# A change to a kernel

A Trainium2 kernel in raw Bass. Each change is traced through the code before it is run; then its result is given, and at the end why.

## The inputs

From the reference program:

~~~python
kernel_name = 'mk_adj_resnorm_d2_adj_r2_be4c98'
~~~

The reference program's inputs, by name, type and shape:

~~~text
x: float32 [64, 128, 512]
adj: float32 [128, 128]
L0_gnn_bias: float32 [128]
L1_gnn_W_lang: float32 [512, 512]
L1_gnn_W_grav: float32 [512, 512]
L1_gnn_W_V: float32 [512, 512]
L1_gnn_W_O: float32 [512, 512]
L1_gnn_gate_logit: float32 []
L1_gnn_log_sigma: float32 []
~~~

## The kernel

This version passes the check below. Parts that the changes do not touch are left out, as marked.

~~~python
import math
from contextlib import ExitStack
import concourse.bass as bass
from concourse import mybir
F32 = mybir.dt.float32
F16 = mybir.dt.float16
BF16 = mybir.dt.bfloat16
I32 = mybir.dt.int32
ALU = mybir.AluOpType
ACT = mybir.ActivationFunctionType
AX = mybir.AxisListType
P = 128
EXPONENT = 0x7F800000
def wait(eng, sem, value):
    if not isinstance(value, int) or value > 0:
        eng.wait_ge(sem, value)
def build(nc, x, adj, bias, wlT, wgT, wv, woT, gate, log_sigma, out):
    B, L, NODES = x.shape
    assert L == P and NODES % P == 0
    KB = NODES // P
# ... lines 21 to 26 left out
    CB = 4
# ... lines 28 to 35 left out
    X_UP, W_UP, A_UP, H_UP, K_UP = 2.0 ** 13, 2.0 ** 14, 2.0 ** 12, 1.0, 2.0 ** 14
    XW_DOWN, U_DOWN, VO_DOWN, V_DOWN = 2.0 ** -17, 2.0 ** -8, 2.0 ** -22, 2.0 ** -8
    M_DOWN, HALF_DOWN = 2.0 ** -16, 2.0 ** -6
# ... lines 39 to 46 left out
    with ExitStack() as ctx:
# ... lines 48 to 53 left out
        bank = bank01 + [pair23[:, i, :] for i in range(2)]
# ... lines 55 to 57 left out
        ident = sb("ident", [P, P])
# ... lines 59 to 84 left out
        up = sb("up", [P, 8])
        col = sb("col", [P, 16])
        D_MAX, D_POW, D_INV, ALPHA_C, CAP_C, KAPPA, W_L, W_G, BETA_C, T0, T1, HK = range(12)
        c1 = lambda i: col[:, i:i + 1]
        deg_m, deg_t, deg_u, dinv, dinv_col = (sb(n, [P, KB]) for n in ("deg_m", "deg_t", "deg_u", "dinv", "dinv_col"))
# ... lines 90 to 107 left out
        KIB = 1024
        arena = sb("arena", [P, 198 * KIB // 4])
        def at(start, free, dt=F32):
            size = (2 if dt == F16 else 4)
            n = 1
            for d in free:
                n *= d
            flat = arena[:, start // 4:(start + n * size) // 4]
            if dt == F16:
                flat = flat.bitcast(F16)
            if len(free) == 1:
                return flat
            names = "abcd"[:len(free)]
            spec = f"p ({' '.join(names)}) -> p {' '.join(names)}"
            return flat.rearrange(spec, **dict(zip(names, free)))
        TILES = B * L // P
        xn_h = at(0, [TILES, NODES], F16)
        xn_l = at(64 * KIB, [TILES, NODES], F16)
# ... lines 126 to 129 left out
        ssum = [at((193 + 2 * i) * KIB - KIB // 2, [NODES]) for i in range(2)]
        w3_h = at(136 * KIB, [KB, NODES], F16)
        w3_l = at(140 * KIB, [KB, NODES], F16)
        UPPER = [d * KB - d * (d - 1) // 2 for d in range(KB)]
# ... lines 134 to 141 stand in the diff
        w_raw = [at(k * KIB, [KB, NODES]) for k in (160, 168, 128, 136)]
        first_x = at(128 * KIB, [GB, NODES])
# ... lines 144 to 151 stand in the diff
        vo_h = [at(k * KIB, [KB, NODES], F16) for k in (144, 152)]
        vo_l = [at(k * KIB, [KB, NODES], F16) for k in (148, 156)]
        vo_raw = at(120 * KIB, [KB, NODES])
        vo_squares = at(80 * KIB, [KB, NODES])
        dinv_rep = rinv_rep[:]
# ... lines 157 to 159 left out
        x_h = at(8 * KIB, [GB, NODES], F16)
        x_l = at(12 * KIB, [GB, NODES], F16)
        x_up = at(184 * KIB, [GB, NODES])
        xw_h = at(16 * KIB, [GB, KB, P], F16)
        xw_l = at(20 * KIB, [GB, KB, P], F16)
        y = at(24 * KIB, [GB, NODES])
        h = [at(32 * KIB, [GB, NODES]), at(40 * KIB, [GB, NODES])]
        hT = [at(k * KIB, [2 * KB, GB, P], F16) for k in (160, 48)]
        hT_h = [t[:, 0:KB, :, :] for t in hT]
        hT_l = [t[:, KB:, :, :] for t in hT]
        h_parts = at(168 * KIB, [GB, 2 * NODES], F16)
# ... lines 171 to 174 left out
        z_h = [at(56 * KIB, [KB, GB, P], F16), at(64 * KIB, [KB, GB, P], F16)]
        z_l = [at(60 * KIB, [KB, GB, P], F16), at(68 * KIB, [KB, GB, P], F16)]
        v_h = at(72 * KIB, [GB, NODES], F16)
        v_l = at(76 * KIB, [GB, NODES], F16)
# ... lines 179 to 182 left out
        k_parts = at(100 * KIB, [2 * GB, P], F16)
        kT = at(108 * KIB, [2 * GB, P], F16)
        kT_h, kT_l = kT[:, 0:GB, :], kT[:, GB:, :]
        half_h = [at(k * KIB, [GB, P], F16) for k in (110, 111)]
        half_l = [at(k * KIB, [GB, P], F16) for k in (112, 113)]
        names = """consts_made picks_made const_steps small_in
# ... lines 189 to 195 stand in the diff
            ln1_var ln1_log ln1_exp ln1_steps ln1_ready h_ready hh_ready hl_ready hT_in hT_ps hT_h_ready hT_l_ready
            zl_ps zl_h_ready zl_l_ready zg_ps zg_h_ready zg_l_ready
            gl_ps gg_ps half_l_ps half_g_ps half_l_h_ready half_g_h_ready half_l_l_ready half_g_l_ready nl_in nl_log nl_exp nl_steps r_ready dg_ready
            dev_ready rn_spread rm_ps sq_ps rn_out rn_in hk_ready e_ready graph_steps cf_steps cf_ready k_ready kg_ready cl_ready
# ... lines 200 to 214 left out
        def _(sp):
            for half in range(2):
                mine = slice(half * CL // 2, (half + 1) * CL // 2)
                sp.dma_start(xc[0][:, mine, :], x_chunk[0][:, mine, :]).then_inc(s["first_half"] if half == 0 else x_loaded[0], 16)
# ... lines 219 to 227 left out
            sp.dma_start(w_raw[1], wgT.rearrange("(k p) e -> p k e", p=P)).then_inc(s["w_in1"], 16)
            sp.wait_ge(s["ssum_ready"], NC)
            sp.dma_start(w_raw[0], wlT.rearrange("(k p) e -> p k e", p=P)).then_inc(s["w_in0"], 16)
            sp.wait_ge(s["xn_l_ready"], (NC - 3) * CL)
            sp.dma_start(w_raw[2], wv.rearrange("(k p) e -> p k e", p=P)).then_inc(s["w_in2"], 16)
            sp.wait_ge(s["xn_l_ready"], (NC - 2) * CL)
            sp.dma_start(w_raw[3], woT.rearrange("(k p) e -> p k e", p=P)).then_inc(s["w_in3"], 16)
            sp.wait_ge(s["w_l_ready"], 1)
# ... lines 236 to 241 stand in the diff
            def load_x(g, slot):
                before = g - 1
                items = before * GB
                sp.wait_ge(s["y_ready"], items)
# ... lines 246 to 248 left out
            def turn_k(g):
                sp.wait_ge(s["kT_l_ready"], g + 1)
                wait(sp, s["out_ps"], g * GB)
                sp.dma_start_transpose(kT, k_parts.rearrange("p b n -> p (b n)")).then_inc(s["kT_in"], 16)
            def turn_h(g, slot):
                items = g * GB - GB
                wait(sp, s["v_ps"], items)
# ... lines 256 to 288 left out
        def _(pool):
            cs = s["const_steps"]
            pool.memset(ident[:], 0.0).then_inc(cs, 1)
            pool.memset(item_of[:], 1.0).then_inc(cs, 1)
            pool.memset(ones[:], 1.0).then_inc(cs, 1)
# ... lines 294 to 302 stand in the diff
                               pattern=[[-1, P]], channel_multiplier=1).then_inc(s["consts_made"], 1)
            pool.iota(rank_i[:], [[1, 8 * ROUNDS]], channel_multiplier=0).then_inc(s["rank_made"], 1)
            pool.wait_ge(s["rank_made"], 1)
# ... lines 306 to 318 stand in the diff
                    pool.affine_select(out=mask[:], in_=adj_sb[:], compare_op=ALU.not_equal, fill=0.0, base=0,
                                       pattern=[[-1, P]], channel_multiplier=1).then_inc(s["consts_made"], 1)
                for t in range(CL):
                    pool.wait_ge(s["xn_h_ready"], c * CL + t + 1)
                    pool.tensor_tensor(xn_l[:, c * CL + t, :], xc[c % SLOTS][:, t, :], xn_h[:, c * CL + t, :],
                                       ALU.subtract).then_inc(s["xn_l_ready"], 1)
            def low(dst, raw, hi, pieces, done):
                n = dst.shape[1]
                for i in range(pieces):
                    mine = slice(i * n // pieces, (i + 1) * n // pieces)
                    last = pool.tensor_tensor(dst[:, mine, :], raw[:, mine, :], hi[:, mine, :], ALU.subtract)
                last.then_inc(done, 1)
            def blocks(m):
                return m.rearrange("p k (c n) -> p (k c) n", n=P)
            for i in range(2):
                pool.wait_ge(s["w_h_ready"], i + 1)
# ... lines 335 to 342 stand in the diff
            def upper_low(n, i):
                pool.wait_ge(s["w_h_ready"], 3 + n)
                pool.wait_ge(s["w_l_ready"], 2 + n)
                low(u_l[i], u_raw[i], u_h[i], BLOCKS // 2, s["w_l_ready"])
            def low_h(g, slot, b):
                pool.wait_ge(s["hh_ready"], g * GB - GB + (b + 1))
                pool.tensor_tensor(h_l[:, b, :], h[slot][:, b, :], h_h[:, b, :], ALU.subtract).then_inc(s["hl_ready"], 1)
            upper_low(1, 0)
            pool.wait_ge(s["w_h_ready"], 5)
            low(blocks(w3_l), blocks(vo_raw), blocks(w3_h), 8, s["w_l_ready"])
            def x_low(g, items):
                for b in items:
                    pool.wait_ge(s["x_up_ready"], g * GB - 2 * GB + (b + 1))
                    pool.wait_ge(s["x_h_ready"], g * GB + (b + 1))
                    low = pool.tensor_tensor(x_l[:, b, :], x_up[:, b, :], x_h[:, b, :], ALU.subtract)
# ... lines 358 to 372 left out
        def _(pe):
            pe.wait_ge(s["consts_made"], 1)
            def keep_warm(n):
                for i in range(n):
# ... lines 377 to 383 stand in the diff
                for k in range(KB):
                    mm = pe.matmul(bank[7][:, k * CB:(k + 1) * CB], ssum[slot][:, k * P:(k + 1) * P], item_of[:],
                                   start=True, stop=True)
                mm.then_inc(s["nrm_ps"], 1)
            def spread(c, slot):
                pe.wait_ge(s["rinv_ready"], c + 1)
                wait(pe, s["xn_ready"], c * CL - CL)
                for k in range(KB):
                    mm = pe.transpose(bank[5 + slot][:, k * P:(k + 1) * P],
                                      rinv_rep[:, k, :], ident[:])
                mm.then_inc(s["spread_ps"], 1)
            def cross_product(r, xh, xl, start, stop):
                mine = slice(r * P, (r + 1) * P)
                pe.matmul(cross_ps[r], xh[:, mine], xl[:, mine], start=start, stop=stop, skip_group_check=True)
            def gram(c, rows, first=False, last=False, ts=range(CL)):
                for t in ts:
                    for r in rows:
# ... lines 401 to 404 left out
                        end = last and t == CL - 1
# ... lines 406 to 408 left out
                        mm = pe.matmul(bank[r][:, 0:NODES - r * P], xh[:, mine], xh[:, r * P:], start=begin,
# ... lines 410 to 412 left out
                        if r < KB - 1:
                            pe.matmul(bank[r][:, P:NODES - r * P], xh[:, mine], xl[:, right], start=False, stop=False)
                            mm = pe.matmul(bank[r][:, P:NODES - r * P], xl[:, mine], xh[:, right], start=False,
                                           stop=end)
                        if end:
                            mm.then_inc(s["gram_ps"], 1)
            def finish_diagonal(r):
                pe.wait_ge(s["cross_out"], r + 1)
                pe.matmul(bank[r][:, 0:P], ident[:], cross[:, r, :], start=False, stop=False, skip_group_check=True)
                pe.matmul(bank[r][:, 0:P], cross[:, r, :], ident[:], start=False, stop=True,
                          skip_group_check=True).then_inc(s["gram_full"], 1)
            def turn(dst, i, j):
                return pe.transpose(dst, S[:, i, j * P:(j + 1) * P], ident[:])
# ... lines 426 to 464 left out
            pe.wait_ge(s["S_ready"], 2)
            turn(bank[7][:, 0:P], 0, 1).then_inc(s["S_turned"], 1)
            turn(bank[5][:, 0:P], 0, 2)
            turn(bank[5][:, P:2 * P], 1, 2).then_inc(s["S_turned"], 1)
            turn(bank[6][:, 0:P], 0, 3)
            turn(bank[6][:, P:2 * P], 1, 3).then_inc(s["S_turned"], 1)
            gram(1, range(2, KB), ts=range(1, CL))
            def needs_along(pair):
                pe.wait_ge(s["need_ready"], pair + 1)
                for t in range(2):
                    mm = pe.transpose(bank[6][0:1, t * P:(t + 1) * P], guess[:, 5, t:t + 1], ident[:])
                mm.then_inc(s["most_ready"], 1)
            for c in range(2, NC):
                if c < NC - 1:
                    gram(c, range(2, KB))
                else:
                    gram(c, range(2, 3), last=True)
                    gram(c, range(3, KB), last=True)
                if c == 3:
                    pe.wait_ge(s["magn_ready"], 4)
                    pe.wait_ge(s["magn_x"], 2)
                    pe.transpose(bank[4][0:8, 0:P], magn[:], ident[:]).then_inc(s["magn_all_ready"], 1)
# ... lines 487 to 490 left out
                if c == 12:
                    pe.wait_ge(s["S_ready"], 5)
                    needs_along(0)
            def project_x(g, b, xh, xl, to=None):
                dst = bank[b] if to is None else to
                for k in range(KB):
                    mm = three(pe, dst[:, k * P:(k + 1) * P],
# ... lines 498 to 541 stand in the diff
                    pe.wait_ge(s["vo_steps"], 4)
                for j in range(KB):
                    mm = three(pe, u_bank[i][d][:, 0:NODES - d * P],
                               wn_h[i][:, j, d * P:(d + 1) * P], wn_l[i][:, j, d * P:(d + 1) * P],
                               wn_h[i][:, j, d * P:], wn_l[i][:, j, d * P:], start=(j == 0), stop=(j == KB - 1))
                mm.then_inc(s["m_ps"], 1)
            def project_ahead(g):
                pe.wait_ge(s["x_l_ready"], g + 1)
                wait(pe, s["k_ready"], g - 1)
                if isinstance(g, int) and g == 1:
                    pe.wait_ge(s["u_out"], 2 * (2 * KB - 1))
                for b in range(GB):
                    project_x(g, b, x_h, x_l, bank[4 + b])
            def mix_nodes(g, b, ks=range(KB)):
                if ks[0] == 0:
                    if isinstance(g, int) and g == 0:
                        pe.wait_ge(s["vo_out"], b + 1)
                    pe.wait_ge(s["xw_l_ready"], g * GB + (b + 1))
                    wait(pe, s["zl_l_ready"], g * GB - GB + (b + 1) if not isinstance(g, int) or g > 0 else 0)
                for k in ks:
                    if isinstance(g, int) and g == 0 and b == 0:
                        pe.wait_ge(s["an_l_ready"], k + 1)
                    mm = three(pe, bank[b][:], xw_h[:, b, k, :], xw_l[:, b, k, :],
                               an_h[:, k, :], an_l[:, k, :], start=(k == 0), stop=(k == KB - 1))
                if ks[-1] == KB - 1:
                    mm.then_inc(s["mix_ps"], 1)
            def first_turn(b):
                pe.wait_ge(s["h_ready"], b + 1)
                for k in range(KB):
                    mm = pe.transpose(bank[b][:, k * P:(k + 1) * P], h[0][:, b, k * P:(k + 1) * P], ident[:])
                mm.then_inc(s["hT_ps"], 1)
            def project_z(g, slot, i, freed, done):
                for n, e in enumerate(E_ORDER):
                    wait(pe, freed[0], freed[1] + (n + 1))
                    for k in range(e + 1):
                        block = UPPER[k] + e - k
                        mm = three(pe, bank[n][:], u_h[i][:, block, :], u_l[i][:, block, :],
                                   hT_h[slot][:, k, :, :], hT_l[slot][:, k, :, :], start=(k == 0), stop=(k == e))
                    mm.then_inc(done, 1)
            def half_products(i, slot, done):
                for b in range(GB):
                    for e in range(KB):
                        mm = three(pe, bank[4 + i][:, b * P:(b + 1) * P], z_h[i][:, e, b, :], z_l[i][:, e, b, :],
# ... lines 585 to 587 left out
            def add_turned(i, done):
                for b in range(GB):
                    mine = bank[4 + i][:, b * P:(b + 1) * P]
                    pe.matmul(mine, half_h[i][:, b, :], ident_up[:], start=False, stop=False, skip_group_check=True)
                    mm = pe.matmul(mine, half_l[i][:, b, :], ident_up[:], start=False, stop=(b == GB - 1),
                                   skip_group_check=True)
# ... lines 594 to 602 left out
            def value_products(slot, b, ks):
                for k in ks:
                    mm = three(pe, bank[b][:], hT_h[slot][:, k, b, :], hT_l[slot][:, k, b, :],
# ... lines 606 to 608 left out
            def turn_k(g):
                pe.wait_ge(s["k_ready"], g + 1)
                for b in range(GB):
                    mm = pe.transpose(bank[6][:, b * P:(b + 1) * P], k_mix[:, b, :], ident[:])
# ... lines 613 to 658 left out
            def last_body(g, slot):
# ... lines 660 to 673 left out
                pe.matmul(bank[5][:], ones[:], diag_g.rearrange("p b n -> p (b n)"), start=False, stop=True,
                          skip_group_check=True).then_inc(s["sq_ps"], 1)
# ... lines 676 to 687 left out
            def degrees(rows):
                for i in rows:
                    pe.wait_ge(s["A_ready"], i + 1)
                    for k in range(KB):
                        mm = pe.matmul(bank[7][:, k:k + 1], A[:, i, k * P:(k + 1) * P], ones[:, 0:1],
                                       start=(i == 0 and k == 0), stop=(i == KB - 1 and k == KB - 1),
# ... lines 694 to 745 stand in the diff
                for t in (1, 2):
                    body(j * 2 + t, t % 2, True)
            body(NG - 3, (NG - 3) % 2, True)
# ... lines 749 to 751 left out
        def _(act):
            act.preload_act_table_set("sqrt_and_others")
            def square(c, half):
                if c == 0 and half == 0:
# ... lines 756 to 758 left out
                if c == 0 and half == 1:
                    act.activation(pair23[:, 0, :], xc[0][:, 2, :], ACT.Square).then_inc(s["first_half"], 1)
                    act.activation(pair23[:, 1, :], xc[0][:, 3, :], ACT.Square).then_inc(s["sq_ready"], 1)
                elif half == 0:
                    wait(act, s["ssum_ready"], c - 1)
                    act.activation(sq[c % 2], xc[c % SLOTS][:, 0:CL // 2, :], ACT.Square).then_inc(s["sq_ready"], 1)
                else:
                    wait(act, s["ssum_ready"], c)
# ... lines 767 to 770 left out
            def repeat(c):
                act.wait_ge(s["rinv_made"], c + 1)
                wait(act, s["spread_ps"], c)
                act.activation(rinv_rep[:].rearrange("p k (b g) -> p (k b) g", b=CB),
                               rinv[:].rearrange("p k b -> p (k b)").unsqueeze(2).broadcast_to([P, KB * CB, LG]),
                               ACT.Copy).then_inc(s["rinv_ready"], 1)
            def high(c, ts):
                n = 1 if c < 2 else len(ts)
                for t in range(ts[0], ts[-1] + 1, n):
                    act.wait_ge(s["xn_ready"], c * CL + t + n)
                    act.activation(xn_h[:, c * CL + t:c * CL + t + n, :], xc[c % SLOTS][:, t:t + n, :],
                                   ACT.Copy).then_inc(s["xn_h_ready"], n)
# ... lines 783 to 821 left out
            def deviation(pair):
                act.wait_ge(s["var_ready"], pair + 1)
                act.activation(guess[:, 3, :], guess[:, 3, :], ACT.Sqrt).then_inc(s["deviation_ready"], 1)
            def fill_out(dst, src, scale=1.0):
                act.activation(dst, src, ACT.Copy, scale=scale).then_inc(s["work_23_ready"], 1)
            act.wait_ge(s["S_turned"], 3)
            for dst, src in ((S[:, 1, 0:P], bank[7][:, 0:P]), (S[:, 2, 0:2 * P], bank[5][:, 0:2 * P]),
                             (S[:, 3, 0:2 * P], bank[6][:, 0:2 * P])):
                act.activation(dst, src, ACT.Copy).then_inc(s["S_ready"], 1)
# ... lines 831 to 834 left out
            act.activation(squares2, w_raw[2], ACT.Square, accum_out=magn[:, 2:3]).then_inc(s["magn_ready"], 1)
            deviation(0)
# ... lines 837 to 842 left out
            act.activation(magn_diag[:], ident[0:8, 0:8], ACT.Copy, scale=magn_top[:]).then_inc(s["roots_made"], 1)
            def weight_high(i):
                raw = w_raw[2 + i]
                act.activation(raw, raw, ACT.Copy, scale=up[:, 2 + i:3 + i]).then_inc(s["w_scaled"], 1)
                act.wait_ge(s["w_scaled"], i + 1)
                act.activation(vo_h[i], raw, ACT.Copy).then_inc(s["w_h_ready"], 1)
            act.wait_ge(s["scale_ready"], 2)
            weight_high(0)
            weight_high(1)
# ... lines 852 to 857 stand in the diff
                               scale=XW_DOWN).then_inc(s["w_scaled"], 1)
                act.wait_ge(s["w_scaled"], 4 + b)
                act.activation(xw_h[:, b, :, :], first_xw[:, b, :, :], ACT.Copy).then_inc(s["xw_h_ready"], 1)
            def x_high(g, slot, loads, items):
                act.wait_ge(s[f"x_in{slot}"], loads * 16)
                wait(act, s["xw_ps"], g * GB)
                for b in items:
                    act.activation(x_h[:, b, :], xg[slot][:, b, :], ACT.Copy,
                                   scale=up[:, 5:6]).then_inc(s["x_h_ready"], 1)
            def x_parts(g, slot, loads, b):
# ... lines 868 to 871 left out
                act.activation(x_up[:, b, :], xg[slot][:, b, :], ACT.Copy, scale=up[:, 5:6]).then_inc(s["x_up_ready"], 1)
                act.activation(x_h[:, b, :], xg[slot][:, b, :], ACT.Copy,
                               scale=up[:, 5:6]).then_inc(s["x_h_ready"], 1)
            def xw_high(g, first):
                for b in range(GB):
                    act.wait_ge(s["xw_ps"], g * GB + (b + 1))
                    act.activation(xw_h[:, b, :, :], bank[first + b][:], ACT.Copy, scale=XW_DOWN).then_inc(s["xw_h_ready"], 1)
            def x_with_bias(g, slot):
                act.wait_ge(s["x_h_ready"], g * GB + GB)
                for b in range(GB):
                    act.activation(xg[slot][:, b, :], xg[slot][:, b, :], ACT.Identity,
                                   bias=bias_c[:]).then_inc(s["x_biased"], 1)
            def log_exp(g, t, ready, logged, done):
                act.wait_ge(ready, g + 1)
# ... lines 886 to 897 stand in the diff
                src = bank[d] if i else bank[4 + d]
                act.activation(u_raw[i][:, UPPER[d], :], src[:, 0:P], ACT.Copy,
                               scale=0.5 * M_DOWN).then_inc(s["u_out"], 1)
                if d < KB - 1:
                    act.activation(u_raw[i][:, UPPER[d] + 1:UPPER[d] + KB - d, :], src[:, P:NODES - d * P],
                                   ACT.Copy, scale=M_DOWN).then_inc(s["u_out"], 1)
            def upper_high(i):
                act.wait_ge(s["u_out"], (2 - i) * (2 * KB - 1))
                act.activation(u_h[i], u_raw[i], ACT.Copy).then_inc(s["w_h_ready"], 1)
            def vo_out(d):
                act.wait_ge(s["vo_ps"], d + 1)
                act.activation(vo_raw[:, d, :], bank[d][:], ACT.Copy, scale=VO_DOWN).then_inc(s["vo_out"], 1)
                act.wait_ge(s["vo_out"], d + 1)
                act.activation(vo_squares[:, d, :], vo_raw[:, d, :], ACT.Square,
                               accum_out=vo_magn[:, d:d + 1]).then_inc(s["vo_magn_ready"], 1)
# ... lines 913 to 916 left out
            act.wait_ge(s["gram_full"], 4)
            s_out(S[:, 3, 3 * P:], bank[3][:, 0:P])
            fill_out(work[:, 2, 3 * P:NODES], bank[2][:, P:2 * P], S_SCALE)
# ... lines 920 to 943 stand in the diff
                act.activation(xg[0][:, items, :], xg[0][:, items, :], ACT.Identity,
                               bias=bias_c[:]).then_inc(s["x_biased"], 1)
            act.wait_ge(s["x_in0"], 16)
            act.wait_ge(s["small_in"], 64)
            x_biased(slice(0, HALF))
            for d in range(KB):
                upper_out(1, d)
# ... lines 951 to 970 stand in the diff
                mine = slice(n * HALF, (n + 1) * HALF)
                act.activation(ln1[:, 1, mine], mv[:, mine, 1], ACT.Ln, bias=eps_c[:]).then_inc(s["ln1_log"], 1)
                act.wait_ge(s["ln1_log"], g * 2 + (n + 1))
                act.activation(ln1[:, 2, mine], ln1[:, 1, mine], ACT.Exp, scale=-0.5).then_inc(s["ln1_exp"], 1)
            def first_norm(g, slot, b):
                act.wait_ge(s["ln1_ready"], g * 2 + (b // HALF + 1))
                act.activation(h[slot][:, b, :], y[:, b, :], ACT.Identity, scale=ln1[:, 3, b:b + 1],
# ... lines 978 to 980 left out
                wait(act, s["hT_in"], g * TURNED - TURNED)
                act.activation(h_h[:, b, :], y[:, b, :], ACT.Identity, scale=ln1[:, 3, b:b + 1],
                               bias=ln1[:, 4, b:b + 1]).then_inc(s["hh_ready"], 1)
            def z_high(g, i, ps, done, n):
                act.wait_ge(ps, g * GB + (n + 1))
                act.activation(z_h[i][:, E_ORDER[n], :, :], bank[n][:].rearrange("p (b n) -> p b n", b=GB),
                               ACT.Copy, scale=U_DOWN).then_inc(done, 1)
            def half_high(g, i, src, ready, done):
                act.wait_ge(ready, g + 1)
                act.activation(half_h[i], src, ACT.Copy, scale=HALF_DOWN).then_inc(done, 1)
            def v_high(g, b):
                act.wait_ge(s["v_ps"], g * GB + (b + 1))
                act.activation(v_h[:, b, :], bank[b][:], ACT.Copy, scale=V_DOWN).then_inc(s["v_h_ready"], 1)
            def k_gravity(g, turned):
                act.wait_ge(s["cf_ready"], g + 1)
                wait(act, s["kT_in"], turned)
                for b in range(GB):
                    last = act.activation(k_g[:, b, :], a_g[:, b, :], ACT.Copy, scale=cf[:, 7, b:b + 1])
                last.then_inc(s["kg_ready"], 1)
            def body(g, slot, has_second, has_previous, loads=0):
# ... lines 1001 to 1032 left out
                for b in range(GB):
                    ex = act.activation(e_g[:, b, :], bank[5][:, b * P:(b + 1) * P], ACT.Exp,
                                        scale=c1(KAPPA), bias=cf[:, 0, b:b + 1])
# ... lines 1036 to 1058 left out
            def turned_k_high(n):
                act.wait_ge(s["kT_ps"], n + 1)
                act.activation(kT_h, bank[6][:].rearrange("p (b n) -> p b n", b=GB), ACT.Copy,
                               scale=K_UP).then_inc(s["kT_h_ready"], 1)
            def last_body(g, slot):
# ... lines 1064 to 1074 left out
                for b in range(GB):
                    ex = act.activation(e_g[:, b, :], bank[5][:, b * P:(b + 1) * P], ACT.Exp,
                                        scale=c1(KAPPA), bias=cf[:, 0, b:b + 1])
# ... lines 1078 to 1084 left out
                for n in range(2):
# ... lines 1086 to 1089 left out
                    act.activation(ln2[:, 2, mine], ln2[:, 1, mine], ACT.Exp, scale=-0.5).then_inc(s["ln2_exp"], 1)
                    if n == 0:
                        act.wait_ge(s["ln2_steps"], g * 3 + 4)
                        for b in range(HALF):
                            act.activation(y2[:, b, :], y2[:, b, :], ACT.Identity, scale=ln2[:, 3, b:b + 1],
                                           bias=ln2[:, 4, b:b + 1]).then_inc(s["o_first"], 1)
            def hT_high(b):
                act.wait_ge(s["hT_ps"], b + 1)
                act.activation(hT_h[0][:, :, b, :], bank[b][:].rearrange("p (k n) -> p k n", k=KB),
                               ACT.Copy).then_inc(s["hT_h_ready"], 1)
            act.wait_ge(s["small_in"], 64)
# ... lines 1101 to 1108 stand in the diff
            first_norm(0, 0, 1)
            x_high(1, 1, 1, range(HALF, GB))
            first_roots(0, 1)
            hT_high(0)
            hT_high(1)
            first_norm(0, 0, 2)
            first_norm(0, 0, 3)
            hT_high(2)
            hT_high(3)
            act.wait_ge(s["vo_steps"], 5)
# ... lines 1119 to 1126 stand in the diff
            act.wait_ge(s["vo_steps"], 8)
            act.activation(vo_raw, vo_raw, ACT.Copy, scale=vo_scale[:, 3:4]).then_inc(s["w_scaled"], 1)
            body(0, 0, True, False, 2)
            with act.Fori(0, NG // 2 - 2) as j:
# ... lines 1131 to 1136 left out
        def _(dve):
            def sum_squares(c):
# ... lines 1139 to 1154 left out
                wait(dve, s["nrm_ps"], c - 1)
                dve.tensor_tensor(ssum[c % 2], pair23[:, 1, :], low[:, 0, :], ALU.add).then_inc(s["ssum_ready"], 1)
            def squared_norms(c):
                dve.wait_ge(s["nrm_ps"], c + 1)
                wait(dve, s["rinv_made"], c)
# ... lines 1160 to 1345 left out
            def keep(pair, picked):
                for t in range(2):
                    r = 2 * pair + t
                    dve.wait_ge(s["pick_steps"], picked)
                    dve.scalar_tensor_tensor(A[:, r, :], work[:, r, 0:NODES], TAKEN, S[:, r, :],
# ... lines 1351 to 1353 left out
            def scales(step):
                if step == 0:
                    dve.wait_ge(s["magn_all_ready"], 1)
                    dve.tensor_reduce(magn_top[:], bank[4][0:8, 0:P], AX.X, ALU.max).then_inc(ss, 1)
# ... lines 1358 to 1363 left out
                                  ALU.bitwise_and).then_inc(ss, 1)
                dve.wait_ge(ss, 3)
                dve.reciprocal(ipw[:], pw[:]).then_inc(ss, 1)
# ... lines 1367 to 1375 stand in the diff
            for r in range(2, KB):
                mine = slice(r * P, (r + 1) * P)
                dve.wait_ge(s["S_ready"], 4 + r)
                dve.tensor_tensor(work[:, r, mine], S[:, r, mine], self_mark[:], ALU.add).then_inc(filled, 1)
            dve.wait_ge(s["S_ready"], 8)
            picked = pick(1, picked)
            keep(1, picked)
            ds_ = s["deg_steps"]
            dve.wait_ge(s["deg_ps"], 1)
            dve.tensor_scalar(deg_m[:], bank[7][:, 0:KB], 1e-34, None, ALU.max).then_inc(s["deg_in"], 1)
            dve.tensor_scalar(dinv[:], bank[7][:, 0:KB], 0.0, None, ALU.is_gt).then_inc(ds_, 1)
            dve.wait_ge(s["roots_made"], 3)
            dve.reciprocal(deg_t[:], deg_t[:]).then_inc(ds_, 1)
            dve.wait_ge(ds_, 2)
            dve.tensor_tensor(deg_u[:], deg_m[:], deg_t[:], ALU.mult).then_inc(ds_, 1)
            dve.wait_ge(ds_, 3)
            dve.scalar_tensor_tensor(deg_u[:], deg_u[:], -0.5, deg_t[:], ALU.mult, ALU.mult).then_inc(ds_, 1)
            dve.wait_ge(ds_, 4)
            dve.scalar_tensor_tensor(deg_t[:], deg_u[:], 1.5, deg_t[:], ALU.add, ALU.mult).then_inc(ds_, 1)
            dve.wait_ge(ds_, 5)
            dve.tensor_tensor(dinv[:], dinv[:], deg_t[:], ALU.mult).then_inc(ds_, 1)
# ... lines 1397 to 1403 stand in the diff
            dve.tensor_scalar(c1(D_POW).bitcast(I32), c1(D_MAX).bitcast(I32), EXPONENT, None,
                              ALU.bitwise_and).then_inc(ds_, 1)
            dve.wait_ge(ds_, 9)
            dve.reciprocal(c1(D_INV), c1(D_POW)).then_inc(ds_, 1)
            dve.wait_ge(ds_, 10)
            dve.tensor_scalar(dinv_col[:], dinv[:], c1(D_INV), A_UP, ALU.mult, ALU.mult).then_inc(ds_, 1)
            dve.wait_ge(ds_, 11)
# ... lines 1411 to 1417 stand in the diff
                    dve.tensor_tensor(an_l[:, i - 1, :], A[:, i - 1, :], an_h[:, i - 1, :],
                                      ALU.subtract).then_inc(s["an_l_ready"], 1)
            dve.wait_ge(s["an_h_ready"], KB)
            dve.tensor_tensor(an_l[:, KB - 1, :], A[:, KB - 1, :], an_h[:, KB - 1, :],
                              ALU.subtract).then_inc(s["an_l_ready"], 1)
            cs = s["col_steps"]
            dve.scalar_tensor_tensor(c1(ALPHA_C), c1(D_POW), ALPHA, c1(D_POW), ALU.mult, ALU.mult).then_inc(cs, 1)
            dve.wait_ge(cs, 1)
            dve.scalar_tensor_tensor(c1(ALPHA_C), c1(ALPHA_C), pw[:, 4:5], pw[:, 5:6], ALU.mult,
                                     ALU.mult).then_inc(s["d_ready"], 1)
            dve.wait_ge(s["w_h_ready"], 3)
            dve.wait_ge(s["w_l_ready"], 2)
            dve.tensor_tensor(u_l[1], u_raw[1], u_h[1], ALU.subtract).then_inc(s["w_l_ready"], 1)
# ... lines 1431 to 1445 left out
            def residual(g, slot, b):
                dve.wait_ge(s["mix_ps"], g * GB + (b + 1))
                dve.wait_ge(s["x_biased"], g * GB - GB + 2 + (b + 1))
                if isinstance(g, int) and g < 2:
                    wait(dve, s["h_ready"], g * (b + 1))
                else:
                    dve.wait_ge(s["hh_ready"], g * GB - 2 * GB + (b + 1))
                dve.scalar_tensor_tensor(y[:, b, :], bank[b][:], c1(ALPHA_C), xg[slot][:, b, :], ALU.mult,
# ... lines 1454 to 1497 left out
            gs, fs = s["graph_steps"], s["cf_steps"]
# ... lines 1499 to 1511 left out
            def body(g, slot, has_second, has_previous):
# ... lines 1513 to 1599 left out
                for b in range(GB):
                    last = dve.scalar_tensor_tensor(k_mix[:, b, :], a_l[:, b, :], cf[:, 3, b:b + 1], k_g[:, b, :],
# ... lines 1602 to 1653 left out
            def last_body(g, slot):
# ... lines 1655 to 1717 left out
                for b in range(GB):
                    last = dve.scalar_tensor_tensor(k_mix[:, b, :], a_l[:, b, :], cf[:, 3, b:b + 1], k_g[:, b, :],
# ... lines 1720 to 1828 left out
~~~

## The check

Each version is built for the chip and then run in the instruction-level simulator with its race detector on. The run must end, and the outputs must be finite and agree with the reference within bounds. A version can fail by a data race, a semaphore race, a deadlock, NaN or inf, wrong values, a read of memory that it has not written, or a refusal by the build. The simulator fills memory that was never written with NaN and refuses most reads of bytes that still belong to an earlier tile.

## Change 1, to the kernel above

~~~diff
--- before.py
+++ after.py
@@ -134,8 +134,10 @@
         BLOCKS = KB * (KB + 1) // 2
         u_h = [at(k * KIB, [BLOCKS, P], F16) for k in (144, 150)]
         u_l = [at(k * KIB, [BLOCKS, P], F16) for k in (147, 153)]
-        wn_h = [at(k * KIB, [KB, NODES], F16) for k in (48, 56)]
-        wn_l = [at(k * KIB, [KB, NODES], F16) for k in (52, 60)]
+        wn = [at(k * KIB, [2 * KB, NODES], F16) for k in (48, 56)]
+        wn_h = [t[:, 0:KB, :] for t in wn]
+        wn_l = [t[:, KB:, :] for t in wn]
+        w_parts = [at(k * KIB, [KB, 2 * NODES], F16) for k in (64, 72)]
         u_raw = [at(k * KIB, [BLOCKS, P]) for k in (88, 94)]
         an_h = at(128 * KIB, [KB, NODES], F16)
         an_l = at(132 * KIB, [KB, NODES], F16)
@@ -144,8 +146,6 @@
         first_x_h = at(136 * KIB, [GB, NODES], F16)
         first_x_l = at(140 * KIB, [GB, NODES], F16)
         first_xw = at(24 * KIB, [GB, KB, P])
-        ident_w = [at(196 * KIB + KIB // 2 + i * KIB // 2, [P]) for i in range(2)]
-        ident_neg = at(197 * KIB + KIB // 2, [P], F16)
         A = work[:, :, 0:NODES]
         squares = at(176 * KIB, [KB, NODES])
         squares2 = at(144 * KIB, [KB, NODES])
@@ -189,7 +189,7 @@
             first_half sq_ready half_summed ssum_ready nrm_ps nrm_in nrm_ready rinv_made rinv_ready spread_ps xn_ready xn_h_ready xn_l_ready gram_ps cross_out gram_full
             S_ready S_turned work_ready work_23_ready pick_steps need_ready most_ready var_ready deviation_ready more_steps0 more_steps1 rank_made A_ready
             w_in0 w_in1 w_in2 w_in3 magn_ready magn_x magn_all_ready roots_made scale_steps scale_ready
-            adj_parts x_biased w_scaled wn_ps wn_h_ready wn_rest wn_out m_ps u_out vo_out vo_magn_ready vo_turned vo_root vo_steps w_h_ready w_l_ready vo_ps
+            adj_parts x_biased w_scaled wn_scaled w_high_made w_low_made wn_in0 wn_in1 m_ps u_out vo_out vo_magn_ready vo_turned vo_root vo_steps w_h_ready w_l_ready vo_ps
             deg_ps deg_steps deg_in dinv_ready dinv_ps d_ready an_h_ready an_l_ready an_f
             col_exp col_steps
             x_in0 x_in1 x_up_ready x_h_ready x_l_ready xw_ps xw_h_ready xw_l_ready mix_ps y_ready stats_ready
@@ -236,6 +236,10 @@
             sp.dma_start(first_x, x_group[0]).then_inc(s["w_in2"], 16)
             sp.wait_ge(s["gram_ps"], 4)
             sp.dma_start(xg[0], x_group[0]).then_inc(s["x_in0"], 16)
+            for n, i in enumerate((1, 0)):
+                for k in range(KB):
+                    sp.wait_ge(s["w_low_made"], n * KB + (k + 1))
+                    sp.dma_start_transpose(wn[i][:, :, k * P:(k + 1) * P], w_parts[i][:, k, :]).then_inc(s[f"wn_in{i}"], 16)
             sp.wait_ge(s["work_ready"], 5)
             sp.wait_ge(s["A_ready"], KB)
             sp.dma_start(xg[1], x_group[1]).then_inc(s["x_in1"], 16)
@@ -294,9 +298,8 @@
             pool.memset(ident_up[:], 0.0).then_inc(cs, 1)
             pool.memset(self_mark[:], 0.0).then_inc(cs, 1)
             pool.memset(magn[:], 1.0).then_inc(cs, 1)
-            pool.memset(ident_neg, 0.0).then_inc(cs, 1)
             pool.memset(eps_c[:], LN_EPS).then_inc(cs, 1)
-            pool.wait_ge(cs, 8)
+            pool.wait_ge(cs, 7)
             pool.affine_select(out=ident[:], in_=ident[:], compare_op=ALU.not_equal, fill=1.0, base=0,
                                pattern=[[-1, P]], channel_multiplier=1).then_inc(s["consts_made"], 1)
             pool.affine_select(out=self_mark[:], in_=self_mark[:], compare_op=ALU.not_equal, fill=SELF, base=0,
@@ -306,13 +309,11 @@
             pool.tensor_copy(rank[:], rank_i[:]).then_inc(s["rank_made"], 1)
             pool.affine_select(out=item_of[:], in_=item_of[:], compare_op=ALU.is_ge, fill=0.0, base=0,
                                pattern=[[-LG, CB]], channel_multiplier=1).then_inc(cs, 1)
-            pool.wait_ge(cs, 9)
+            pool.wait_ge(cs, 8)
             pool.affine_select(out=item_of[:], in_=item_of[:], compare_op=ALU.is_ge, fill=0.0, base=LG - 1,
                                pattern=[[LG, CB]], channel_multiplier=-1).then_inc(s["consts_made"], 1)
             pool.affine_select(out=ident_up[:], in_=ident_up[:], compare_op=ALU.not_equal, fill=1.0 / HALF_DOWN,
                                base=0, pattern=[[-1, P]], channel_multiplier=1).then_inc(s["picks_made"], 1)
-            pool.affine_select(out=ident_neg, in_=ident_neg, compare_op=ALU.not_equal, fill=-1.0, base=0,
-                               pattern=[[-1, P]], channel_multiplier=1).then_inc(s["picks_made"], 1)
             for c in range(NC):
                 if c == 2:
                     pool.wait_ge(s["small_in"], 64)
@@ -335,8 +336,18 @@
                 low(blocks(vo_l[i]), blocks(w_raw[2 + i]), blocks(vo_h[i]), 8, s["w_l_ready"])
             pool.wait_ge(s["adj_parts"], 2)
             pool.tensor_tensor(adj_l[:], adj_sb[:], adj_h[:], ALU.subtract).then_inc(s["adj_parts"], 1)
+            def weight_low(n, i):
+                pool.wait_ge(s["w_high_made"], n + 1)
+                half = NODES // 2
+                for k in range(KB):
+                    for c in range(0, NODES, half):
+                        last = pool.tensor_tensor(w_parts[i][:, k, NODES + c:NODES + c + half],
+                                                  w_raw[i][:, k, c:c + half], w_parts[i][:, k, c:c + half], ALU.subtract)
+                    last.then_inc(s["w_low_made"], 1)
+            weight_low(0, 1)
             pool.wait_ge(s["x_h_ready"], GB)
             low(blocks(first_x_l), blocks(first_x), blocks(first_x_h), 8, s["x_l_ready"])
+            weight_low(1, 0)
             for b in range(GB):
                 pool.wait_ge(s["xw_h_ready"], b + 1)
                 low(xw_l[:, b, :, :], first_xw[:, b, :, :], xw_h[:, b, :, :], 2, s["xw_l_ready"])
@@ -377,7 +388,7 @@
                     pe.matmul(bank[4][:, 0:P], ones[:], ident[:], start=True, stop=True)
             keep_warm(16)
             pe.wait_ge(s["consts_made"], 3)
-            pe.wait_ge(s["picks_made"], 2)
+            pe.wait_ge(s["picks_made"], 1)
             def item_sums(c, slot):
                 pe.wait_ge(s["ssum_ready"], c + 1)
                 wait(pe, s["nrm_in"], c)
@@ -498,44 +509,26 @@
                                xh[:, b, k * P:(k + 1) * P], xl[:, b, k * P:(k + 1) * P],
                                adj_h[:], adj_l[:], start=True, stop=True)
                 mm.then_inc(s["xw_ps"], 1)
-            def turn_weight(i, j, ks=range(KB)):
-                n = (1 - i) * KB + j
-                pe.wait_ge(s[f"w_in{i}"], 16)
-                pe.wait_ge(s["scale_ready"], 4)
-                wait(pe, s["wn_out"], n - 1)
-                for k in ks:
-                    mm = pe.matmul(bank[4 + j % 2][:, k * P:(k + 1) * P], w_raw[i][:, k, j * P:(j + 1) * P],
-                                   ident_w[i], start=(k == 0), stop=(k == KB - 1), skip_group_check=True)
-                if ks[-1] == KB - 1:
-                    mm.then_inc(s["wn_ps"], 1)
             finish_diagonal(2)
             finish_diagonal(3)
-            turn_weight(1, 0, range(0, 2))
-            pe.wait_ge(s["S_ready"], 6)
-            turn(bank[7][:, P:2 * P], 2, 3).then_inc(s["S_turned"], 1)
-            turn_weight(1, 0, range(2, KB))
-            turn_weight(1, 1)
             def first_project(b):
                 pe.wait_ge(s["adj_parts"], 3)
                 pe.wait_ge(s["x_l_ready"], 1)
                 pe.wait_ge(s["vo_out"], b + 1)
                 project_x(0, b, first_x_h, first_x_l, first_bank[b])
             OUT_OF_ROW = [2, 4, 6, 7]
-            def vo_product(d):
+            def vo_product(d, fs=range(KB)):
                 pe.wait_ge(s["w_l_ready"], 2)
                 if d == 2:
                     pe.wait_ge(s["S_ready"], 8)
-                for f in range(KB):
+                for f in fs:
                     mm = three(pe, bank[d][:], vo_h[0][:, f, d * P:(d + 1) * P], vo_l[0][:, f, d * P:(d + 1) * P],
                                vo_h[1][:, f, :], vo_l[1][:, f, :], start=(f == 0), stop=(f == KB - 1))
-                mm.then_inc(s["vo_ps"], 1)
-            def less_high(i, j):
-                pe.wait_ge(s["wn_h_ready"], (1 - i) * KB + j + 1)
-                pe.matmul(bank[4 + j % 2][:], ident_neg, wn_h[i][:, j, :], start=False, stop=True,
-                          skip_group_check=True).then_inc(s["wn_rest"], 1)
+                if fs[-1] == KB - 1:
+                    mm.then_inc(s["vo_ps"], 1)
             u_bank = [[bank[4 + d] for d in range(KB)], [bank[d] for d in range(KB)]]
             def upper_product(i, d):
-                pe.wait_ge(s["wn_out"], (2 - i) * KB)
+                pe.wait_ge(s[f"wn_in{i}"], KB * 16)
                 if i:
                     pe.wait_ge(s["xw_h_ready"], d + 1)
                 elif d == KB - 1:
@@ -694,52 +687,42 @@
                                        skip_group_check=True)
                 if rows[-1] == KB - 1:
                     mm.then_inc(s["deg_ps"], 1)
-            vo_product(0)
-            less_high(1, 0)
-            less_high(1, 1)
+            vo_product(0, range(0, 1))
+            pe.wait_ge(s["S_ready"], 6)
+            turn(bank[7][:, P:2 * P], 2, 3).then_inc(s["S_turned"], 1)
+            vo_product(0, range(1, KB))
             vo_product(1)
-            turn_weight(1, 2)
-            turn_weight(1, 3)
             vo_product(2)
             degrees(range(0, 2))
-            less_high(1, 2)
-            less_high(1, 3)
             vo_product(3)
-            needs_along(1)
             for b in range(GB):
                 first_project(b)
-            for d in range(KB):
+            upper_product(1, 0)
+            needs_along(1)
+            for d in range(1, KB):
                 upper_product(1, d)
+            upper_product(0, 0)
             degrees(range(2, KB))
-            turn_weight(0, 0)
-            turn_weight(0, 1)
+            upper_product(0, 1)
             pe.wait_ge(s["dinv_ready"], 1)
             for k in range(KB):
-                mm = pe.transpose(bank[6][:, k * P:(k + 1) * P], dinv_rep[:, k, :], ident[:])
+                mm = pe.transpose(bank[7][:, k * P:(k + 1) * P], dinv_rep[:, k, :], ident[:])
             mm.then_inc(s["dinv_ps"], 1)
-            less_high(0, 0)
-            less_high(0, 1)
-            turn_weight(0, 2)
-            turn_weight(0, 3)
+            upper_product(0, 2)
             for k in range(KB):
                 for b in range(2):
                     mix_nodes(0, b, range(k, k + 1))
             pe.wait_ge(s["vo_magn_ready"], KB)
             pe.transpose(bank[7][0:KB, 0:P], vo_magn[:, 0:KB], ident[:]).then_inc(s["vo_turned"], 1)
-            less_high(0, 2)
-            less_high(0, 3)
             mix_nodes(0, 2)
             pe.wait_ge(s["vo_steps"], 3)
             pe.matmul(bank[7][:, 0:KB], ones[0:KB, :], vo_diag[:], start=True, stop=True).then_inc(s["vo_turned"], 1)
             mix_nodes(0, 3)
-            upper_product(0, 0)
             first_turn(0)
             first_turn(1)
-            upper_product(0, 1)
+            upper_product(0, 3)
             first_turn(2)
             first_turn(3)
-            upper_product(0, 2)
-            upper_product(0, 3)
             pe.wait_ge(s["w_l_ready"], 3)
             body(0, 0, True)
             with pe.Fori(0, NG // 2 - 2) as j:
@@ -852,6 +835,14 @@
             act.activation(adj_sb[:], adj_sb[:], ACT.Copy, scale=up[:, 4:5]).then_inc(s["adj_parts"], 1)
             act.wait_ge(s["adj_parts"], 1)
             act.activation(adj_h[:], adj_sb[:], ACT.Copy).then_inc(s["adj_parts"], 1)
+            def weight_scaled(i):
+                act.activation(w_raw[i], w_raw[i], ACT.Copy, scale=up[:, i:i + 1]).then_inc(s["wn_scaled"], 1)
+            def weight_part(n, i):
+                act.wait_ge(s["wn_scaled"], n + 1)
+                act.activation(w_parts[i][:, :, 0:NODES], w_raw[i], ACT.Copy).then_inc(s["w_high_made"], 1)
+            weight_scaled(1)
+            weight_part(0, 1)
+            weight_scaled(0)
             def first_xw_high(b):
                 act.wait_ge(s["xw_ps"], b + 1)
                 act.activation(first_xw[:, b, :, :], first_bank[b][:].rearrange("p (k n) -> p k n", k=KB), ACT.Copy,
@@ -886,12 +877,6 @@
                 act.activation(t[:, 1, :], t[:, 0, :], ACT.Ln).then_inc(logged, 1)
                 act.wait_ge(logged, g + 1)
                 act.activation(t[:, 2, :], t[:, 1, :], ACT.Exp, scale=-0.5).then_inc(done, 1)
-            def turned_high(i, j):
-                act.wait_ge(s["wn_ps"], (1 - i) * KB + j + 1)
-                act.activation(wn_h[i][:, j, :], bank[4 + j % 2][:], ACT.Copy).then_inc(s["wn_h_ready"], 1)
-            def turned_low(i, j):
-                act.wait_ge(s["wn_rest"], (1 - i) * KB + j + 1)
-                act.activation(wn_l[i][:, j, :], bank[4 + j % 2][:], ACT.Copy).then_inc(s["wn_out"], 1)
             def upper_out(i, d):
                 n = (1 - i) * KB
                 act.wait_ge(s["m_ps"], n + d + 1)
@@ -920,24 +905,15 @@
             act.wait_ge(s["S_turned"], 4)
             fill_out(work[:, 3, 2 * P:3 * P], bank[7][:, P:2 * P])
             act.activation(S[:, 3, 2 * P:3 * P], bank[7][:, P:2 * P], ACT.Copy).then_inc(s["S_ready"], 1)
-            turned_high(1, 0)
-            turned_high(1, 1)
             act.wait_ge(s["w_in2"], 32)
             act.activation(first_x, first_x, ACT.Copy, scale=up[:, 5:6]).then_inc(s["w_scaled"], 1)
-            turned_low(1, 0)
-            turned_low(1, 1)
-            deviation(1)
             act.wait_ge(s["w_scaled"], 3)
             act.wait_ge(s["w_l_ready"], 2)
             act.activation(first_x_h, first_x, ACT.Copy).then_inc(s["x_h_ready"], GB)
-            vo_out(0)
-            turned_high(1, 2)
-            turned_high(1, 3)
-            vo_out(1)
-            vo_out(2)
-            turned_low(1, 2)
-            turned_low(1, 3)
-            vo_out(3)
+            deviation(1)
+            weight_part(1, 0)
+            for d in range(KB):
+                vo_out(d)
             for b in range(GB):
                 first_xw_high(b)
             def x_biased(items):
@@ -951,20 +927,15 @@
             x_biased(slice(HALF, GB))
             act.wait_ge(s["deg_in"], 1)
             act.activation(deg_t[:], deg_m[:], ACT.Sqrt).then_inc(s["roots_made"], 1)
-            turned_high(0, 0)
-            turned_high(0, 1)
-            turned_low(0, 0)
-            turned_low(0, 1)
             upper_high(1)
+            upper_out(0, 0)
+            upper_out(0, 1)
             def an_high(i):
                 act.wait_ge(s["an_f"], i + 1)
                 act.activation(an_h[:, i, :], A[:, i, :], ACT.Copy).then_inc(s["an_h_ready"], 1)
-            an_high(0)
-            an_high(1)
-            turned_high(0, 2)
-            an_high(2)
-            turned_high(0, 3)
-            an_high(3)
+            for i in range(KB):
+                an_high(i)
+            upper_out(0, 2)
             act.preload_act_table_set("natural_log_exp_and_others")
             def first_roots(g, n):
                 act.wait_ge(s["stats_ready"], g * 2 + (n + 1))
@@ -1101,8 +1072,6 @@
             act.activation(c1(T0), gate_c[:], ACT.Exp, scale=-1.0).then_inc(s["col_exp"], 1)
             act.activation(c1(T1), ls_c[:], ACT.Exp, scale=-2.0).then_inc(s["col_exp"], 1)
             x_high(1, 1, 1, range(0, 1))
-            turned_low(0, 2)
-            turned_low(0, 3)
             x_high(1, 1, 1, range(1, HALF))
             first_roots(0, 0)
             first_norm(0, 0, 0)
@@ -1119,8 +1088,7 @@
             act.activation(vo_scale[:, 1:2], vo_scale[:, 0:1], ACT.Ln).then_inc(s["vo_root"], 1)
             act.wait_ge(s["vo_root"], 1)
             act.activation(vo_scale[:, 0:1], vo_scale[:, 1:2], ACT.Exp, scale=0.5).then_inc(s["vo_root"], 1)
-            for d in range(KB):
-                upper_out(0, d)
+            upper_out(0, KB - 1)
             upper_high(0)
             act.wait_ge(s["x_l_ready"], 2)
             x_with_bias(1, 1)
@@ -1367,9 +1335,6 @@
                 dve.wait_ge(ss, 4)
                 dve.tensor_scalar(up[:, 0:5], ipw[:, 0:5], W_UP, None, ALU.mult).then_inc(s["scale_ready"], 1)
                 dve.tensor_scalar(up[:, 5:6], ipw[:, 5:6], X_UP, None, ALU.mult).then_inc(s["scale_ready"], 1)
-                dve.wait_ge(s["scale_ready"], 1)
-                for i in range(2):
-                    dve.tensor_scalar(ident_w[i], ident[:], up[:, i:i + 1], None, ALU.mult).then_inc(s["scale_ready"], 1)
             picked = pick(0, 0, scales)
             keep(0, picked)
             filled = s["work_23_ready"]
@@ -1397,7 +1362,7 @@
             dve.wait_ge(ds_, 6)
             dve.tensor_copy(dinv_rep, dinv[:].unsqueeze(2).broadcast_to([P, KB, P])).then_inc(s["dinv_ready"], 1)
             dve.wait_ge(s["dinv_ps"], 1)
-            dve.tensor_reduce(c1(D_MAX), bank[6][:], AX.X, ALU.max).then_inc(ds_, 1)
+            dve.tensor_reduce(c1(D_MAX), bank[7][:], AX.X, ALU.max).then_inc(ds_, 1)
             dve.wait_ge(ds_, 7)
             dve.tensor_scalar(c1(D_MAX), c1(D_MAX), 1e-30, None, ALU.max).then_inc(ds_, 1)
             dve.wait_ge(ds_, 8)
@@ -1411,7 +1376,7 @@
             dve.tensor_scalar(dinv_col[:], dinv_col[:], c1(D_INV), None, ALU.mult).then_inc(ds_, 1)
             dve.wait_ge(ds_, 12)
             for i in range(KB):
-                dve.scalar_tensor_tensor(A[:, i, :], A[:, i, :], dinv_col[:, i:i + 1], bank[6][:], ALU.mult,
+                dve.scalar_tensor_tensor(A[:, i, :], A[:, i, :], dinv_col[:, i:i + 1], bank[7][:], ALU.mult,
                                          ALU.mult).then_inc(s["an_f"], 1)
                 if i:
                     dve.wait_ge(s["an_h_ready"], i)
~~~

### Trace

1. Hunks in order.
- Arena: `wn` [8, 512] F16 at 48 and 56 KiB, new `w_parts` [4, 1024] F16 at 64 and 72 KiB. `ident_w` and `ident_neg` go.
- Names: `wn_ps`, `wn_h_ready`, `wn_rest`, `wn_out` out; `wn_scaled`, `w_high_made`, `w_low_made`, `wn_in0/1` in.
- SP: eight transposes `w_parts` -> `wn`.
- Pool: one memset and one select fewer, waits 8->7, 9->8; `weight_low` added.
- PE: `picks_made` wait 2->1; `turn_weight` and `less_high` removed; `vo_product` split; upper products reordered; dinv moved to bank 7.
- ACT: `weight_scaled` and `weight_part` added; turned copies removed; `upper_out(0, d)` moved up.
- DVE: `ident_w` removed (`scale_ready` now ends at 2); bank 6 becomes bank 7.

2. Pool counts. The memsets are ident, item_of, ones, ident_up, self_mark, magn, eps_c: 7. The first `item_of` select makes 8. The wait values agree. `picks_made` now reaches 1 through `ident_up`, and the printed wait asks for 1.

3. Does `w_parts` overwrite live data? `xn_l` spans 64 to 128 KiB, 1 KiB per tile. `xc[0][:, 3, :]` with the half-chunk code gives CL = 4, so 64 to 80 KiB holds chunks 0 to 3. `w_parts[1]` (72 to 80) is chunks 2 and 3, written by ACT before `act.wait_ge(s["gram_full"], 4)`. Before it ACT passes `act.wait_ge(s["scale_ready"], 2)`; DVE makes that after `dve.wait_ge(s["magn_all_ready"], 1)`, which PE increments at `if c == 3`, after `gram(3, range(2, KB))`. Rows 0 and 1 were finished before `S_ready` 2. The Trainium skill's tensor-engine page says matmuls complete in program order, so every read of chunks 0 to 3 is over. The 16 KiB is exactly what that point frees.

4. Does `wn` at 48 to 64 KiB hit `xn_h` chunks 12 to 15? The transposes stand behind `sp.wait_ge(s["gram_ps"], 4)`, the last increment being row 3 of chunk 15. `cross_product` for row 3 also reads `xh`; its call is among left-out lines. The printed name list holds no separate semaphore for a finished cross product (`gram_ps cross_out gram_full`), which suggests that it precedes the `gram_ps` matmul, but the place is not shown.

5. In-place scaling. `weight_scaled(1)` writes `w_raw[1]`, loaded under `w_in1`. Scale factors come from the magnitudes of all weights, so the `scale_ready` chain orders loads and squares before it. `weight_part(0,1)` waits `wn_scaled` 1; `weight_part(1,0)` waits 2. Factors are `up[:, 1:2]` and `up[:, 0:1]`, the ones `ident_w` carried.

6. Low parts. `weight_low(0, 1)` waits `w_high_made` 1 and writes columns 512 to 1023 in two halves per k, four increments; the second call brings 8. SP waits 1 to 4 for i = 1, then 5 to 8 for i = 0. An increment on the second half covers the first, since each Pool core takes its shares in order.

7. Transpose layout. Input [128, 1024], output [128, 8, 128]: `wn[p, j, kP+q] = w_parts[q, k, jP+p]`. The removed matmul gave `out[m, kP+n] = w_raw[n, k, jP+m]`: equal, with j 0 to 3 high and 4 to 7 low. F16, 128 partitions, destination steps of 256 bytes: within the DMA page's constraints (2-byte, multiple of 16, 32-byte aligned). All printed transposes issue from SP, one stream. `pe.wait_ge(s[f"wn_in{i}"], KB * 16)` asks for 64, the full total of four DMAs per semaphore, so no partial count can satisfy it.

8. Later users of these bytes. hT[0] (160 to 168) overlays `w_raw[0]`: `hT_high(0)` waits `hT_ps`, behind `upper_product(0,0)`, which waited `wn_in0` 64, so Pool's reads are done. z[1] and v (64 to 80) and hT[1], z[0] (48 to 64) come in `body`, behind all upper products on PE.

9. Banks 0 to 3. `vo_product(0, range(0, 1))` now runs ahead of the `S_ready` 6 wait. Is bank 0 still read? PE already passed `S_ready` 5 and `need_ready` 1 at c == 12, after rows 0 and 1 were consumed. Bank 2 keeps the `S_ready` 8 wait, and bank 3 follows it. The split keeps `start` only at f = 0, and bank 7 is written between, not bank 0.

10. Bank 7. `degrees(range(0, 2))` opens a group, and until `degrees(range(2, KB))` PE writes only banks 0 to 3, 6 (`needs_along`) and 4. The group survives. DVE reads degrees before `dinv_ready`; the dinv transposes wait for that. DVE reads bank 7 through `an_f` 4; the `vo_magn` transpose follows mix_nodes with `an_l_ready` 4, which is later on DVE and behind ACT's `an_f` 4. `upper_product(0,3)` keeps `vo_steps` 4. Bank 6 for `upper_product(0,2)` follows `dinv_ready`, after pair 1's picks.

11. Counts on `m_ps`: PE order (1,0..3), (0,0), (0,1), (0,2), (0,3); `upper_out` waits 1 to 8 in that order. `u_out` reaches 7, then 14. `mix_nodes` into banks 0 to 3 needs `an_l_ready`, after ACT's `an_high`, after `upper_out(1, *)`.

12. Deadlock, front part. PE `upper_product(1,0)` needs `wn_in1` and `xw_h_ready` 1; ACT reaches `first_xw_high` after `deviation(1)`, `weight_part(1,0)`, `vo_out`. `deviation(1)` needs DVE's variance, which follows `S_ready` 8, already made by ACT. `needs_along(1)` now follows, and nothing ACT awaits before it depends on it. Pool: `weight_low(0,1)`, first_x_l on `x_h_ready` 4, `weight_low(1,0)` on `w_high_made` 2, all made earlier by ACT. SP's later `xg[1]` load waits no cycle.

13. Deadlock, middle. ACT waits `m_ps` 5 and 6 before `an_high`; PE issues those two products before `dinv_ready`. `roots_made` 3 is incremented before them on ACT, so `dinv_ready` comes. `upper_out(0,2)` waits `m_ps` 7, issued right after the dinv transposes.

14. Deadlock, end. `upper_product(0,3)` now stands between `first_turn(1)` and `first_turn(2)` and waits `vo_steps` 4. Could DVE's step 4 sit behind work that needs `hT_high(2)`? Lines 1431 to 1445, 1454 to 1497, 1499 to 1511 and, at the end, 1720 to 1828 are left out. Steps up to 3 must precede `mix_nodes(0,3)`, and the ACT root work starts only at step 5; what stands ahead of step 4 on DVE is not shown. No printed line closes a cycle.

15. Weighing. No printed line gives a fault. Two places not fully shown are the row 3 cross product and DVE's placement of step 4. The riskiest new access is ACT's write of `w_parts[1]` over `xn_l` chunks 2 and 3, closed by the `magn_all_ready` increment after `gram(3, ...)`. The forecast is that the version passes.

Verdict before the run: it passes the check (chance of passing: 77 in 100).

### Result

The version passed the check. It also gave the right result on a Trainium2 chip.

## Why change 1 passed

A near version failed with a semaphore race:

~~~text
SemaphoreRace: PE (I-2083) waits for semaphore $149 wn_in >= 64, which can be met by SP (I-95) (incremented it to 16), SP (I-97) (incremented it to 32), SP (I-99) (incremented it to 48), SP (I-101) (incremented it to 64) and also by SP (I-99) (incremented it to 48), SP (I-101) (incremented it to 64), SP (I-103) (incremented it to 80), SP (I-105) (incremented it to 96): on hardware the wait may pass after either.
~~~

From that version to this one:

~~~diff
--- before.py
+++ after.py
@@ -190,5 +190,5 @@
             S_ready S_turned work_ready work_23_ready pick_steps need_ready most_ready var_ready deviation_ready more_steps0 more_steps1 rank_made A_ready
             w_in0 w_in1 w_in2 w_in3 magn_ready magn_x magn_all_ready roots_made scale_steps scale_ready
-            adj_parts x_biased w_scaled wn_scaled w_high_made w_low_made wn_in m_ps u_out vo_out vo_magn_ready vo_turned vo_root vo_steps w_h_ready w_l_ready vo_ps
+            adj_parts x_biased w_scaled wn_scaled w_high_made w_low_made wn_in0 wn_in1 m_ps u_out vo_out vo_magn_ready vo_turned vo_root vo_steps w_h_ready w_l_ready vo_ps
             deg_ps deg_steps deg_in dinv_ready dinv_ps d_ready an_h_ready an_l_ready an_f
             col_exp col_steps
@@ -240,5 +240,5 @@
                 for k in range(KB):
                     sp.wait_ge(s["w_low_made"], n * KB + (k + 1))
-                    sp.dma_start_transpose(wn[i][:, :, k * P:(k + 1) * P], w_parts[i][:, k, :]).then_inc(s["wn_in"], 16)
+                    sp.dma_start_transpose(wn[i][:, :, k * P:(k + 1) * P], w_parts[i][:, k, :]).then_inc(s[f"wn_in{i}"], 16)
             sp.wait_ge(s["work_ready"], 5)
             sp.wait_ge(s["A_ready"], KB)
@@ -529,5 +529,5 @@
             u_bank = [[bank[4 + d] for d in range(KB)], [bank[d] for d in range(KB)]]
             def upper_product(i, d):
-                pe.wait_ge(s["wn_in"], (2 - i) * KB * 16)
+                pe.wait_ge(s[f"wn_in{i}"], KB * 16)
                 if i:
                     pe.wait_ge(s["xw_h_ready"], d + 1)
~~~

The easiest place to break was the hand-over of eight transposes to PE. SP issues four for `wn[1]`, then four for `wn[0]`, each adding 16, and between them waits only on `w_low_made`, which says that Pool has produced a source and nothing about an earlier transpose having landed.

The near version counted all eight on `wn_in`. For i = 1 its wait was `(2 - i) * KB * 16` = 64. The message says that I-95 to I-101 can meet it, and also that I-99, I-101, I-103 and I-105 can. The last two bring the count to 80 and 96, so they are the fifth and sixth of the eight, the first two transposes of the second weight, and PE could start `upper_product(1, 0)` before all of `wn[1]` is there.

The passing lines are `.then_inc(s[f"wn_in{i}"], 16)` and `pe.wait_ge(s[f"wn_in{i}"], KB * 16)`. Each semaphore receives 4 × 16 = 64 in all, so 64 needs every increment of that weight. The rule is in the Trainium skill's DMA page: completion is not FIFO per issuing engine, and increments of a later DMA can fill a count meant for an earlier one on a shared semaphore. The message agrees. The page describes stale data on trn2 for that pattern; the near version on a chip was not run.

The trace in hindsight. The forecast was right. Step 7 decided it: "the full total of four DMAs per semaphore, so no partial count can satisfy it".

One phrase in that step is false: "destination steps of 256 bytes". Successive j rows of `wn` lie `NODES` = 512 F16 elements apart, 1024 bytes; 256 bytes is the run of 128 elements and the offset from one k to the next. Alignment to 32 bytes still holds.

Step 10's list of banks rests on `first_bank`, whose definition is not printed. Step 4's cross product and step 14's placement of `vo_steps` 4 rested on left-out lines. The pass leaves no fault found by the check at these three places; it does not show the hidden lines themselves.

To carry over. When a change moves operands by several DMAs in groups, check that each wait asks for the full total of its semaphore, or that later DMAs on the same semaphore are ordered after that wait or after the increments that it counts.
